# A change to a kernel

A Trainium2 kernel in raw Bass. Each change is traced through the code before it is run; then its result is given, and at the end why.

## The inputs

From the reference program:

~~~python
kernel_name = 'mk_flamingo_gated_d1_seqx_r4_28e059'
~~~

The reference program's inputs, by name, type and shape:

~~~text
x: float32 [16, 256, 512]
ctx_2048: float32 [16, 256, 512]
g_xattn: float32 [1]
g_ffn: float32 [1]
L0_xattn_time_decay: float32 [512]
L0_xattn_time_first: float32 [512]
L0_ffn_router: float32 [512, 8]
L0_ffn_w_up_gate: float32 [8, 512, 704]
L0_ffn_w_down: float32 [8, 352, 512]
L0_ffn_shared_w_up_gate: float32 [512, 2816]
L0_ffn_shared_w_down: float32 [1408, 512]
~~~

## The kernel

This version passes the check below. Parts that the changes do not touch are left out, as marked.

~~~python
from collections import namedtuple
from contextlib import ExitStack
import concourse.bass as bass
from concourse import mybir
F32, F16, U32 = mybir.dt.float32, mybir.dt.float16, mybir.dt.uint32
ALU, ACT, AX = mybir.AluOpType, mybir.ActivationFunctionType, mybir.AxisListType
P = 128
BATCH, STEPS, D = 16, 256, 512
KT = D // P
TILES = BATCH * STEPS // P
UNITS = BATCH
UT = STEPS // P
UN = UT * P
# ... lines 14 to 24 left out
JT = J // P
# ... lines 26 to 33 left out
FIRST_HELD = UNITS - HELD
HTILES = HELD * UT
SP_N = 3
LOOP = (1, 6)
STAGE_AT = {
    "stats_x": (-21, -16),
    "norm_k": (-19, -13),
    "turn_k": (-18, -12),
    "factors": (-16, -10),
    "turn_v": (-16, -10),
    "den": (-14, -9),
    "num": (-13, -8),
    "divide": (-12, -7),
    "turn_y": (-11, -6),
    "add_y": (-10, -5),
    "norm_x2": (-9, -4),
    "split_x": (-8, -3),
# ... lines 51 to 60 stand in the diff
            (1, 5): [9], (1, 7): [10]}
W_LOAD_AT = {(-2, 6): [4, 5], (-2, 9): [6, 7], (-1, 1): [8], (-1, 2): [9, 10]}
D_LOAD_AT = {(0, 3): range(0, 4), (0, 4): range(4, 8), (0, 5): range(8, JT)}
class Unit(namedtuple("Unit", "n i")):
    @property
    def v(self):
        return 2 * self.n + self.i
    @property
    def par(self):
        return self.i % 2
    @property
    def half(self):
        return self.n + self.i // 2
    @property
    def fixed(self):
        return isinstance(self.n, int)
    def shift(self, d):
        return Unit(self.n, self.i + d)
    def exists(self):
        return not self.fixed or 0 <= self.v < UNITS
    def tile(self, k):
        return UT * self.v + k
# ... lines 83 to 91 left out
LAST = [Route(GROUPS - 1, 14 * (GROUPS - 1), TILES - GT, UT), Route(GROUPS, 14 * (GROUPS - 1) + 12, TILES - UT, UT)]
# ... lines 93 to 97 left out
def build(nc, x, ctx_in, g_x, g_f, t_decay, t_first, router, w_ug, w_dn, s_ug, s_dn, out):
    es = ExitStack()
    with es:
# ... lines 101 to 104 left out
        def sem(name):
            return es.enter_context(nc.semaphore(name))
# ... lines 107 to 117 left out
        sU = wreg[:, 0:JT * 2048].rearrange("p (m g h k c) -> p m g h k c", m=JT, g=2, h=2, k=KT)
        sD = wreg[:, JT * 2048:JT * 3072].rearrange("p (j h c) -> p j h c", j=JT, h=2)
        hh = hreg[:, :].rearrange("p (u j h t) -> p u j h t", u=3, j=JT, h=2)
        ust = ([acc[:, (16 + 2 * m) * D:(18 + 2 * m) * D] for m in range(8)] +
               [hreg[:, HW + 2048 * r:HW + 2048 * (r + 1)].bitcast(F32) for r in range(2)] + [wsp[:, 0:1024]])
        ust = [t.rearrange("p (g k c) -> p g k c", g=2, k=KT) for t in ust]
# ... lines 124 to 166 left out
        assert fr[0] <= FIRST_HELD * UT * D
# ... lines 168 to 207 left out
        sp_waits = sem("sp_waits"); dve_waits = sem("dve_waits"); pool_waits = sem("pool_waits"); act_waits = sem("act_waits")
        tab_in = sem("tab_in"); tab_turned = sem("tab_turned")
        const_in = sem("const_in"); pmade = sem("pmade"); tabs = sem("tabs")
        exps = sem("exps"); consts = sem("consts"); rhi = sem("rhi"); rlo = sem("rlo")
        x_in = [[sem(f"x_in{p}{k}") for k in range(UT)] for p in range(2)]; v_in = [sem(f"v_in{r}") for r in range(2)]
        bn_done = [sem(f"bn{n}") for n in range(2)]; inv_done = [sem(f"inv{n}") for n in range(2)]
        k_norm = sem("k_norm"); k_turned = sem("k_turned"); v_turned = sem("v_turned"); v_used = sem("v_used")
        ek_ready = sem("ek_ready"); k2_ready = sem("k2_ready")
        d_used = sem("d_used"); scanned_d = sem("scanned_d"); summed_d = sem("summed_d"); nd_ready = sem("nd_ready")
        carried = sem("carried"); scanned = sem("scanned"); summed = sem("summed")
        rcp_done = sem("rcp_done"); y_done = sem("y_done"); y_turned = sem("y_turned"); x2_done = sem("x2_done")
        xln_ready = sem("xln_ready"); xhi_ready = sem("xhi_ready"); xlo_ready = sem("xlo_ready")
        xhl_stored = [sem(f"xhl_stored{r}") for r in range(2)]
        x_turned = [sem(f"x_turned{r}") for r in range(2)]
# ... lines 222 to 228 stand in the diff
        down_ready = sem("down_ready"); down_added = sem("down_added")
        rsteps = sem("rsteps"); pos_ready = sem("pos_ready"); diff_ready = sem("diff_ready"); wexp_ready = sem("wexp_ready")
        tr_steps = sem("tr_steps")
        slots_zeroed = sem("slots_zeroed"); zeros_made = sem("zeros_made"); slots_sent = sem("slots_sent")
        slots_back = sem("slots_back"); slots_turned = sem("slots_turned"); gidx_ready = sem("gidx_ready")
        eidx_ready = sem("eidx_ready")
        gathered = [sem(f"gathered{r}") for r in range(4)]
        xg_turned = [[sem(f"xg_turned{r}{t}") for t in range(2)] for r in range(2)]
        def pair_of(e, p):
            return e // 2 if isinstance(e, int) else (e - p) // 2
        def turn_done(e, p, j, t):
            q = EC * p + j
            return xg_turned[q % 2][t], 16 * (EC * pair_of(e, p) + q // 2 + 1)
        ew_in = [sem(f"ew_in{r}") for r in range(2)]
        ew_hi = sem("ew_hi"); ew_lo = sem("ew_lo")
        eup_ready = sem("eup_ready"); esilu_done = sem("esilu_done"); eh_ready = sem("eh_ready")
        ehhi_ready = sem("ehhi_ready"); ehlo_ready = sem("ehlo_ready")
        edown_ready = sem("edown_ready"); ostaged = sem("ostaged")
        rows_added = [sem(f"rows_added{r}") for r in range(2)]; stage_free = sem("stage_free"); moe_started = sem("moe_started")
        sums_in = sem("sums_in")
        combined = sem("combined"); out_stored = sem("out_stored")
# ... lines 250 to 264 left out
        def _(sp):
            def wait_alone(s, v):
                sp.wait_ge(s, v)
                sp.sem_inc(sp_waits, 1)
            def load_x(u, k):
                c = u.tile(k)
                sp.dma_start(acc_tile(c), x_rows[bass.ds(c * P, P), :]).then_inc(x_in[u.par][k], 16)
            def load_ctx(c, r):
                sp.dma_start(ctxb[r], ctx_rows[bass.ds(c * P, P), :]).then_inc(v_in[r], 16)
            def load_u(m):
                for g in range(2):
                    sp.dma_start(ust[m][:, g], ug_v[:, g, m]).then_inc(wu_in[m], 16)
            def load_d(j):
                sp.dma_start(dst[j], dn_v[:, j]).then_inc(wd_in[j], 16)
            def turn_and_store(u, k):
# ... lines 280 to 283 left out
                sp.dma_start_transpose(
                    xT[:, u.par, :, :, k * P:(k + 1) * P].rearrange("p h k t -> p (h k) t"), x16[k]).then_inc(x_turned[k], 16)
                sp.dma_start(xhl_d[bass.ds(c * P, P), :], x16[k]).then_inc(xhl_stored[k], 16)
            def start_sums(u):
                wait_alone(down_added, UT * u.v + UT)
                sp.dma_start(moe_d[bass.ds(u.v * UN, UN), :].rearrange("(j p) d -> p j d", p=P),
                             acc[:, bass.ds(u.v * UT * D, UT * D)].rearrange("p (j d) -> p j d", j=UT)).then_inc(moe_started, 16)
            def unit(u, first=0):
                for s in range(first, JT):
                    if s == 1 and not (u.fixed and not 2 <= u.v < FIRST_HELD + 2):
                        start_sums(u.shift(-2))
                    for v, k in tiles_at("turn_v", u, s):
                        if v.shift(1).exists():
                            wait_alone(v_turned, v.tile(k) + 1)
                            load_ctx(v.tile(k) + 2, k)
                    for m in W_LOAD_AT.get(key(u, s), ()):
                        load_u(m)
                    for v, k in tiles_at("split_x", u, s):
                        turn_and_store(v, k)
# ... lines 303 to 309 stand in the diff
                    if key(u, s) == (0, 7):
                        sp.wait_ge(pmade, PMADE)
                        sp.dma_start(moe_d[NTOK - HTILES * P:NTOK + 2 * P, :].rearrange("(p a) (b c) -> p (a b) c", p=P, c=P),
                                     zeros[:, :].unsqueeze(1).to_broadcast([P, (HTILES + 2) * KT, P])).then_inc(moe_started, 16)
            for k in range(UT):
                load_x(Unit(0, 0), k)
                load_ctx(k, k)
            load_u(0)
            for k in range(UT):
                load_x(Unit(0, 1), k)
            for m in range(1, 4):
                load_u(m)
            unit(Unit(0, -2), 1)
            for v in range(-1, 2):
                unit(Unit(0, v))
            with sp.Fori(*LOOP) as n:
                for i in range(2):
                    unit(Unit(n, i))
            for v in range(2 * LOOP[1], UNITS - 1):
                unit(Unit(0, v))
            def load_chunk(e, p, q):
                w = WCH * e + q
                r = (p + q) % 2
                if isinstance(e, int) and w < 2:
                    sp.wait_ge(xlo_ready, TILES)
                else:
                    wait_alone(ew_lo, w - 1)
                if q < 2 * KT:
                    k, g = q // 2, q % 2
                    src = w_ug[bass.ds(e, 1), k * P:(k + 1) * P, g * I:(g + 1) * I].rearrange("e k c -> (e k) c")
                    sp.dma_start(wst[r][:, 0:I], src).then_inc(ew_in[r], 16)
                else:
                    j = q - 2 * KT
                    src = w_dn[bass.ds(e, 1), j * P:j * P + IM[j], :].rearrange("e k c -> (e k) c")
                    sp.dma_start(wst[r][0:IM[j], :], src).then_inc(ew_in[r], 16)
            def turn_slots(e, p, j):
                cc = EC * e + j
                for t in range(2):
# ... lines 348 to 351 left out
                    sp.dma_start_transpose(
# ... lines 353 to 366 left out
            with sp.Fori(0, E // 2 - 1) as i:
# ... lines 368 to 371 left out
            for r in range(2):
                sp.wait_ge(rows_added[r], 16 * E * ET // 2)
            held = FIRST_HELD * UN
            sp.dma_start(sums, moe_d[held:NTOK, :].rearrange("(j p) d -> p j d", p=P)).then_inc(sums_in, 16)
            for lo in range(0, held, held // 2):
                sp.dma_start(out_rows[lo:lo + held // 2, :].rearrange("(p a) d -> p (a d)", p=P),
                             moe_d[lo:lo + held // 2, :].rearrange("(p a) d -> p (a d)", p=P)).then_inc(out_stored, 16)
            for c in range(FIRST_HELD * UT, TILES):
                sp.wait_ge(down_added, c + 1)
                sp.dma_start(out_rows[c * P:(c + 1) * P, :], acc[:, c * D:(c + 1) * D]).then_inc(out_stored, 16)
            sp.wait_ge(out_stored, 16 * (2 + HTILES))
            sp.wait_ge(moe_started, 16 * MOE_PARTS)
            for r in range(2):
                sp.wait_ge(xhl_stored[r], 16 * UNITS)
            sp.wait_ge(slots_sent, 16 * TOPK * TILES)
        @block.gpsimd
        def _(pool):
# ... lines 389 to 416 left out
            def inv_std(n, c):
                wait_alone(bn_done[n], 2 * c + 2)
                if not (isinstance(c, int) and c == 0):
                    wait_alone((k_norm, xhi_ready)[n], c)
                pool.tensor_scalar(ve[:, n:n + 1], mv[:, n, 1:2], EPS, None, ALU.add).then_inc(inv_done[n], 1)
                pool.wait_ge(inv_done[n], 3 * c + 1)
                pool.tensor_tensor(rstd[:, n:n + 1], ve[:, n:n + 1], mhalf[:, :], ALU.pow).then_inc(inv_done[n], 1)
                wait_alone(inv_done[n], 3 * c + 2)
                pool.tensor_scalar(nmr[:, n:n + 1], mv[:, n, 0:1], rstd[:, n:n + 1], -1.0, ALU.mult,
                                   ALU.mult).then_inc(inv_done[n], 1)
            def factors(c):
                first = isinstance(c, int) and c == 0
                if first:
                    pool.wait_ge(exps, 3)
                ekv = ek.rearrange("p (k t) -> p k t", k=KT)
                pool.wait_ge(ek_ready, c + 1)
                if not first:
                    pool.wait_ge(scanned, c)
                pool.tensor_tensor(scan_in[:, 1, :, 1:SEG], ekv, e12[:, 0, :].unsqueeze(2).to_broadcast([P, KT, P]),
                                   ALU.mult)
                if not first:
                    pool.wait_ge(y_done, c)
                pool.tensor_tensor(nd[:, 1], ekv, e12[:, 1, :].unsqueeze(2).to_broadcast([P, KT, P]),
                                   ALU.mult).then_inc(k2_ready, 1)
            def add_den(c):
                pool.wait_ge(d_used, c + 1)
                pool.wait_ge(scanned_d, c + 1)
                pool.tensor_tensor(nd[:, 1], nd[:, 1], scan_out[:, 1, :, 0:P], ALU.add).then_inc(summed_d, 1)
            def add_num(c):
                pool.wait_ge(scanned, c + 1)
                pool.tensor_tensor(nd[:, 0], nd[:, 0], scan_out[:, 0, :, 0:P], ALU.add).then_inc(summed, 1)
# ... lines 448 to 454 left out
            def split_up_lo(m):
                pool.wait_ge(wu_hi, m + 1)
                pool.tensor_tensor(sU[:, m, :, 1], ust[m], sU[:, m, :, 0], ALU.subtract).then_inc(wu_lo, 1)
            def split_down_lo(m):
                pool.wait_ge(wd_hi, m + 1)
                pool.tensor_tensor(sD[:, m, 1], dst[m], sD[:, m, 0], ALU.subtract).then_inc(wd_lo, 1)
            def hidden_lo(u, m):
# ... lines 462 to 464 left out
                pool.tensor_tensor(hh[:, u.par, m, 1, :], srng[:, r, :], hh[:, u.par, m, 0, :], ALU.subtract).then_inc(hlo_ready, 1)
            def unit(u, first=0):
                for s in range(first, JT):
# ... lines 468 to 471 left out
                    for v, k in tiles_at("factors", u, s):
                        factors(v.tile(k))
                    for v, k in tiles_at("den", u, s):
                        add_den(v.tile(k))
                    for v, k in tiles_at("num", u, s):
                        add_num(v.tile(k))
                    for v, k in tiles_at("add_y", u, s):
                        inv_std(1, v.tile(k))
                    for v, k in tiles_at("stats_x", u, s):
                        inv_std(0, v.tile(k))
                    for m in UP_LO_AT.get(key(u, s), ()):
                        split_up_lo(m)
                    for m in DN_LO_AT.get(key(u, s), ()):
                        split_down_lo(m)
                    if u.par == 0 and s > 7 and not (u.fixed and (u.v < 2 or u.v == UNITS - 2)):
                        for t in ((0,), (1,), (2, 3))[s - 8]:
                            send_slots(group_route(u.half - 1), t)
                    if u.fixed and u.v == UNITS - 3 and s == 10:
# ... lines 490 to 497 stand in the diff
                for i in range(2):
                    unit(Unit(n, i))
            for v in range(2 * LOOP[1], UNITS - 1):
                unit(Unit(0, v))
            for m in (JT - 2, JT - 1):
                hidden_lo(Unit(0, UNITS - 2), m)
            for r in LAST:
                for t in range(UT):
                    send_slots(r, t)
            pool.wait_ge(slots_sent, 16 * TOPK * TILES)
            pool.dma_start(tokt, slot_d[0:E * CAP, :].rearrange("(a b) o -> a b o", b=P)).then_inc(slots_back, 16)
            pool.wait_ge(gidx_ready, 3)
            for r in range(2):
                pool.wait_ge(xhl_stored[r], 16 * UNITS)
                pool.wait_ge(x_turned[r], 16 * UNITS)
# ... lines 513 to 553 left out
        def _(act):
# ... lines 555 to 572 left out
            def split_up_hi(m):
                act.wait_ge(wu_in[m], 32)
                act.activation(ust[m], ust[m], ACT.Copy, scale=WS).then_inc(wu_sc, 1)
                act.wait_ge(wu_sc, m + 1)
                act.activation(sU[:, m, :, 0], ust[m], ACT.Copy).then_inc(wu_hi, 1)
            def norm_k(c):
                if not (isinstance(c, int) and c == 0):
                    wait_alone(k_turned, c)
                wait_alone(inv_done[0], 3 * c + 3)
                act.activation(kbuf, acc_tile(c), ACT.Identity, bias=nmr[:, 0:1], scale=rstd[:, 0:1]).then_inc(k_norm, 1)
            def exp_k(c):
                act.wait_ge(k_turned, c + 1)
                if not (isinstance(c, int) and c == 0):
                    act.wait_ge(k2_ready, c)
                act.activation(ek, PT[:, :], ACT.Exp).then_inc(ek_ready, 1)
            def norm_x2(u, k):
                c = u.tile(k)
                if not (u.fixed and u.v == 0):
                    wait_alone(xlo_ready, c - 1)
                    wait_alone(xhl_stored[k], 16 * u.v)
                    wait_alone(x_turned[k], 16 * u.v)
                wait_alone(inv_done[1], 3 * c + 3)
                act.activation(xln[k], acc_tile(c), ACT.Identity, bias=nmr[:, 1:2], scale=rstd[:, 1:2]).then_inc(xln_ready, 1)
                act.activation(x16[k][:, 0:D], acc_tile(c), ACT.Identity, bias=nmr[:, 1:2],
                               scale=rstd[:, 1:2]).then_inc(xhi_ready, 1)
            def gate_factors():
                act.wait_ge(const_in, 16 * 3)
                act.activation(gates[:, 2:4], gates[:, 0:2], ACT.Tanh).then_inc(exps, 1)
                act.activation(rt_w[:, 0], rt_f[:, :, :], ACT.Copy, scale=WS).then_inc(rhi, 1)
# ... lines 602 to 604 left out
            def hidden_silu(u, m):
                n = JT * u.v + m
                r = m % SP_N
                act.wait_ge(up_ready, n + 1)
                free = ring_of(u, m)
                if free is not None:
                    act.wait_ge(hlo_ready, free)
                act.activation(srng[:, r, :], PU[r][:, 0:UN], ACT.Silu, scale=1.0 / WS).then_inc(silu_done, 1)
            def hidden_hi(u, m, buf):
                n = JT * u.v + m
                r = m % SP_N
                if m == 0:
# ... lines 617 to 623 stand in the diff
                        act.wait_ge(wd_lo, JT)
                        act.wait_ge(moe_started, 16 * MOE_PARTS)
                act.wait_ge(h_ready, n + 1)
                act.activation(hh[:, buf, m, 0, :], srng[:, r, :], ACT.Copy).then_inc(hhi_ready, 1)
            def buf_of(u):
                return 2 if u.fixed and u.v == UNITS - 1 else u.par
            def unit(u, first=0, also=None):
                for s in range(first, JT):
                    for v, k in tiles_at("norm_x2", u, s):
                        norm_x2(v, k)
                    for v, k in tiles_at("norm_k", u, s):
# ... lines 635 to 642 stand in the diff
                    elif u.par == 1 and s == 8 and not (u.fixed and u.v < 0):
                        exp_diff(group_route(u.half))
                    for m in UP_HI_AT.get(key(u, s), ()):
                        split_up_hi(m)
                    for m in DN_HI_AT.get(key(u, s), ()):
                        split_down_hi(m)
                    if not (u.fixed and u.v < 0):
                        if s > 0:
                            hidden_hi(u, s - 1, buf_of(u))
                        elif not (u.fixed and u.v == 0):
                            hidden_hi(u.shift(-1), JT - 1, u.shift(-1).par)
# ... lines 654 to 661 stand in the diff
                    unit(Unit(n, i))
            for v in range(2 * LOOP[1], UNITS - 1):
                unit(Unit(0, v))
            def weights_hi(e, p, q, half):
                r = (p + q) % 2
                act.wait_ge(ew_in[r], 16 * (WCH * half + (WCH * p + q) // 2 + 1))
                if q < 2 * KT:
                    act.activation(eU[p][:, q % 2, 0, q // 2], wst[r][:, 0:I], ACT.Copy, scale=WS).then_inc(ew_hi, 1)
                else:
                    j = q - 2 * KT
                    act.activation(eD[p][0:IM[j], j, 0], wst[r][0:IM[j], :], ACT.Copy, scale=WS).then_inc(ew_hi, 1)
            def expert_hidden(e, p, j, m):
# ... lines 674 to 700 left out
            unit(Unit(0, UNITS - 1), 0, lambda q: weights_hi(0, 0, q, 0))
            hidden_hi(Unit(0, UNITS - 1), JT - 1, 2)
# ... lines 703 to 710 left out
        def _(pe):
# ... lines 712 to 715 left out
            def turn_k(u, k):
                c = u.tile(k)
                pe.wait_ge(k_norm, c + 1)
                if not (u.fixed and u.v == 0):
                    pe.wait_ge(x2_done, c - 1)
                elif k == 1:
                    pe.wait_ge(ek_ready, 1)
                turn(PT, kbuf).then_inc(k_turned, 1)
            def turn_v(u, k):
                c = u.tile(k)
                if not (u.fixed and u.v == 0 and k == 0):
                    pe.wait_ge(v_used, c)
                else:
                    pe.wait_ge(exps, 3)
                pe.wait_ge(v_in[k], 16 * (u.v + 1))
                turn(PR, ctxb[k]).then_inc(v_turned, 1)
            def turn_y(u, k):
                c = u.tile(k)
                pe.wait_ge(y_done, c + 1)
                if u.fixed and u.v == UNITS - 1 and k == 1:
                    pe.wait_ge(x2_done, c)
                else:
                    pe.wait_ge(ek_ready, c + 2)
                turn(PT, nd[:, 0].rearrange("p k t -> p (k t)")).then_inc(y_turned, 1)
            def logits(u, k):
                c = u.tile(k)
                pe.wait_ge(x_turned[k], 16 * (u.v + 1))
                if isinstance(c, int) and c == 0:
                    pe.wait_ge(rlo, 1)
                else:
                    pe.wait_ge(logits_taken, c)
                if k == 1 and u.fixed and u.v == UNITS - 1:
                    pe.wait_ge(rsteps, LAST[0].base + LAST[0].pre + 1)
                elif k == 1 and u.par == 0 and not (u.fixed and u.v == 0):
                    r = group_route(u.half - 1)
                    pe.wait_ge(rsteps, r.base + r.pre + 1)
                for hl in range(2):
                    for kt in range(KT):
                        mm = pe.matmul(PL[:, 0:2 * E], xT[:, u.par, hl, kt, k * P:(k + 1) * P], rt_w[:, :, kt, :],
                                       start=(hl == 0 and kt == 0), stop=(hl == 1 and kt == KT - 1))
                mm.then_inc(logits_ready, 1)
            def positions(r, taken):
                pe.wait_ge(rsteps, r.base + r.pre)
                pe.wait_ge(logits_taken, taken)
                pe.matmul(PL[:, 0:r.nt * E], pref[:, 0, :], ohs[:, 0:r.nt, :], start=True, stop=False)
                pe.matmul(PL[:, 0:r.nt * E], pref[:, 1, :], ohx[:, 0:r.nt, :], start=False, stop=True).then_inc(pos_ready, 1)
            def up_pair(u, m, attend, attend_late):
                n = JT * u.v + m
                r = m % SP_N
                if m == 0:
# ... lines 766 to 772 stand in the diff
                done = 0
                for gu in range(2):
                    for kt in range(KT):
                        for a, b in ((0, 0), (0, 1), (1, 0)):
                            if done == 9:
                                attend()
                            if done == 18:
                                attend_late()
                            mm = pe.matmul(PU[r][:, gu * UN:(gu + 1) * UN], sU[:, m, gu, a, kt, :], xT[:, u.par, b, kt, :],
                                           start=(kt == 0 and a + b == 0), stop=(kt == KT - 1 and a == 1))
                            done += 1
                mm.then_inc(up_ready, 1)
            def turn_table():
                pe.wait_ge(slots_back, 16)
                pe.wait_ge(v_used, TILES)
                for n in range(2):
                    pe.transpose(PR[:, n * E * ET:(n + 1) * E * ET], tokt[:, :, n],
                                 ident[0:E * ET, 0:E * ET]).then_inc(slots_turned, 1)
            def down_block(u, j):
                if u.fixed and u.v == 0:
                    pe.wait_ge(wd_lo, j + 1)
                elif j == 0:
                    pe.wait_ge(down_added, UT * u.v)
                pe.wait_ge(hlo_ready, JT * u.v + j + 1)
                for t in range(UT):
# ... lines 798 to 802 left out
            def unit(u, first=0):
                for s in range(first, JT):
                    for v, k in tiles_at("turn_k", u, s):
                        turn_k(v, k)
                    def attend():
                        for v, k in tiles_at("turn_v", u, s):
                            turn_v(v, k)
                        for v, k in tiles_at("logits", u, s):
                            logits(v, k)
                        if u.fixed and u.v >= UNITS - 2:
                            if s == (7 if u.v == UNITS - 2 else 1):
                                positions(LAST[u.par], TILES - 1 + u.par)
                        elif u.par == 1 and s == 8 and not (u.fixed and u.v < 0):
                            positions(group_route(u.half), UT * u.v + 3)
# ... lines 817 to 829 stand in the diff
                            down_block(u.shift(-1), s)
# ... lines 831 to 838 stand in the diff
                    unit(Unit(n, i))
            for v in range(2 * LOOP[1], UNITS):
                unit(Unit(0, v))
            def up_chunk(e, p, j):
                cc = EC * e + j
                if j == 0:
                    pe.wait_ge(ew_lo, WCH * (e + 1))
                for t in range(2):
                    pe.wait_ge(*turn_done(e, p, j, t))
                for m in range(IT):
                    n = IT * cc + m
                    r = (p + j + m) % 2
# ... lines 851 to 853 left out
                    else:
                        pe.wait_ge(h_ready, JT * UNITS)
# ... lines 856 to 882 left out
            def held_down(u, t):
                PX = (PD, (PT, PR))[u % 2][t]
                if u == UNITS - 1:
                    pe.wait_ge(down_added, UT * (u - 2) + t + 1)
                buf = 2 if u == UNITS - 1 else u % 2
# ... lines 888 to 896 left out
            pe.wait_ge(down_added, FIRST_HELD * UT)
# ... lines 898 to 904 left out
            for u in range(FIRST_HELD + 1, UNITS):
                if u % 2 == 0:
                    pe.wait_ge(ostaged, ET * E)
                for t in range(UT):
                    held_down(u, t)
        @block.vector
        def _(dve):
# ... lines 912 to 914 left out
            def decay_table():
                dve.wait_ge(exps, 2)
                dve.tensor_copy(decay[:, :, 3:SEG], decay[:, :, 2].unsqueeze(2).to_broadcast([P, KT, SEG - 3])).then_inc(tabs, 1)
                dve.tensor_copy(decay[:, :, 1], decay[:, :, 2]).then_inc(tabs, 1)
                dve.memset(decay[:, :, 0], 0.0).then_inc(tabs, 1)
                dve.memset(lt[:, :], 0.0).then_inc(tabs, 1)
                dve.memset(topv[:, :], 0.0).then_inc(tabs, 1)
                dve.wait_ge(tabs, TABS - 1)
            def gate_table():
                dve.wait_ge(exps, 4)
                dve.tensor_scalar(gates[:, 0:1], gates[:, 3:4], 1.0 / (WS * HS), None, ALU.mult).then_inc(tabs, 1)
                dve.wait_ge(rhi, 1)
                dve.scalar_tensor_tensor(out=rt_w[:, 1], in0=rt_f[:, :, :], scalar=WS, in1=rt_w[:, 0],
                                         op0=ALU.mult, op1=ALU.subtract).then_inc(rlo, 1)
                dve.wait_ge(tabs, TABS)
# ... lines 930 to 938 left out
            def stats_x(u, k):
                wait_alone(x_in[u.par][k], 16 * (u.half + 1))
                stats(u.tile(k), 0)
            def den(u, k):
                c = u.tile(k)
                v = PR[:, :].rearrange("p (k t) -> p k t", k=KT)
                dve.wait_ge(k2_ready, c + 1)
                if k == 0:
                    dve.memset(scan_in[:, :, :, 0], 0.0).then_inc(carried, 1)
                    dve.memset(nd[:, 1, :, 0], 1.0).then_inc(nd_ready, 1)
                else:
                    dve.wait_ge(scanned, c)
                    dve.tensor_copy(scan_in[:, :, :, 0], scan_out[:, :, :, P]).then_inc(carried, 1)
                    dve.sem_inc(nd_ready, 1)
                dve.wait_ge(v_turned, c + 1)
                dve.wait_ge(nd_ready, c + 1)
                if not (u.fixed and u.v == 0 and k == 0):
                    dve.wait_ge(y_turned, c)
                dve.tensor_tensor(nd[:, 0], v, nd[:, 1], ALU.mult).then_inc(d_used, 1)
                dve.wait_ge(carried, c + 1)
                if not (u.fixed and u.v == 0 and k == 0):
                    dve.wait_ge(summed, c)
                dve.tensor_tensor_scan(scan_out[:, 1].rearrange("p k s -> p (k s)"), decay.rearrange("p k s -> p (k s)"),
                                       scan_in[:, 1].rearrange("p k s -> p (k s)"), 0.0, ALU.mult, ALU.add).then_inc(scanned_d, 1)
            def num(u, k):
                c = u.tile(k)
                v = PR[:, :].rearrange("p (k t) -> p k t", k=KT)
                dve.tensor_tensor(scan_in[:, 0, :, 1:SEG], v, scan_in[:, 1, :, 1:SEG], ALU.mult).then_inc(v_used, 1)
                dve.wait_ge(v_used, c + 1)
                dve.tensor_tensor_scan(scan_out[:, 0].rearrange("p k s -> p (k s)"), decay.rearrange("p k s -> p (k s)"),
                                       scan_in[:, 0].rearrange("p k s -> p (k s)"), 0.0, ALU.mult, ALU.add).then_inc(scanned, 1)
            def divide(c):
                wait_alone(summed_d, c + 1)
                dve.reciprocal(nd[:, 1], nd[:, 1]).then_inc(rcp_done, 1)
                dve.wait_ge(rcp_done, c + 1)
                dve.wait_ge(summed, c + 1)
                dve.tensor_tensor(nd[:, 0], nd[:, 0], nd[:, 1], ALU.mult).then_inc(y_done, 1)
            def add_y(c):
                dve.wait_ge(y_turned, c + 1)
                dve.scalar_tensor_tensor(out=acc_tile(c), in0=PT[:, :], scalar=gates[:, 2:3], in1=acc_tile(c),
                                         op0=ALU.mult, op1=ALU.add).then_inc(x2_done, 1)
                wait_alone(x2_done, c + 1)
                stats(c, 1)
            def split_x(u, k):
                c = u.tile(k)
                dve.wait_ge(xln_ready, c + 1)
                dve.wait_ge(xhi_ready, c + 1)
                dve.tensor_tensor(x16[k][:, D:2 * D], xln[k], x16[k][:, 0:D], ALU.subtract).then_inc(xlo_ready, 1)
            def choose_experts(c):
                dve.wait_ge(logits_ready, c + 1)
                dve.tensor_reduce(lt[:, :], PL[:, 0:2 * E].rearrange("p (n e) -> p e n", n=2), AX.X, ALU.add).then_inc(logits_taken, 1)
                wait_alone(logits_taken, c + 1)
                dve.max(top8[:, :], lt[:, :]).then_inc(top_steps, 1)
                wait_alone(top_steps, 4 * c + 1)
                dve.max_index(top8i[:, :], top8[:, :], lt[:, :]).then_inc(top_steps, 1)
# ... lines 994 to 999 stand in the diff
                dve.wait_ge(silu_done, n + 1)
                dve.scalar_tensor_tensor(out=srng[:, r, :], in0=PU[r][:, UN:2 * UN], scalar=HS / WS, in1=srng[:, r, :],
                                         op0=ALU.mult, op1=ALU.mult).then_inc(h_ready, 1)
            def hidden_lo(u, m, buf):
                n = JT * u.v + m
                r = m % SP_N
                dve.wait_ge(hlo_ready, n)
                dve.wait_ge(hhi_ready, n + 1)
                dve.tensor_tensor(hh[:, buf, m, 1, :], srng[:, r, :], hh[:, buf, m, 0, :], ALU.subtract).then_inc(hlo_ready, 1)
            def slot_indices():
                dve.wait_ge(slots_turned, 2)
# ... lines 1011 to 1026 left out
            def route_choices(r):
                wait_alone(top_steps, 4 * (r.c0 + r.nt))
                vg, tg, nt = chosen(topv, r), chosen(topi, r), r.nt
                dve.tensor_tensor(wexp[:, 0, 0:nt], vg[:, 1], vg[:, 0], ALU.subtract).then_inc(diff_ready, 1)
# ... lines 1031 to 1050 left out
            def address_slots(r):
# ... lines 1052 to 1063 left out
                tstep(r, 8, dve.tensor_tensor(sl, sl, tr, ALU.subtract))
# ... lines 1065 to 1071 left out
            def unit(u, first=0, also=None):
                for s in range(first, JT):
                    if not (u.fixed and u.v < 0):
# ... lines 1075 to 1077 left out
                        if u.fixed and u.v == UNITS - 1 and s >= 2:
                            hidden_lo(u, s - 2, 2)
                    if s == 0 and not (u.fixed and not 2 <= u.v < FIRST_HELD + 2):
                        for t in range(UT):
                            add_down(UT * (u.v - 2) + t, t, PD)
                    for v, k in tiles_at("add_y", u, s):
                        add_y(v.tile(k))
                    for v, k in tiles_at("choose", u, s):
                        if k == 1 and not (u.fixed and u.v == UNITS - 1):
                            choose_experts(v.tile(k))
                    if u.fixed and u.v == UNITS - 1 and s == 0:
                        choose_experts(TILES - 1)
                    for v, k in tiles_at("stats_x", u, s):
                        stats_x(v, k)
                    for v, k in tiles_at("split_x", u, s):
                        split_x(v, k)
# ... lines 1094 to 1106 stand in the diff
                    if u.fixed and u.v >= UNITS - 2:
                        if s == (5 if u.v == UNITS - 2 else 0):
                            route_choices(LAST[u.par])
                        if s == (8 if u.v == UNITS - 2 else 1):
                            route_slots(LAST[u.par])
                    elif u.par == 1 and not (u.fixed and u.v < 0):
                        if s == 7:
                            route_choices(group_route(u.half))
                        if s == 9:
                            take_positions(group_route(u.half))
                            if u.fixed and u.v == UNITS - 3:
                                count_slots(group_route(u.half))
                                address_slots(group_route(u.half))
                    elif not (u.fixed and u.v < 2):
                        if s == 5:
                            count_slots(group_route(u.half - 1))
                        if s == 7:
# ... lines 1124 to 1131 stand in the diff
                    unit(Unit(n, i))
            for v in range(2 * LOOP[1], UNITS - 1):
                unit(Unit(0, v))
            def weights_lo(e, p, q):
                w = WCH * e + q
                r = (p + q) % 2
                dve.wait_ge(ew_hi, w + 1)
                if q < 2 * KT:
                    dve.scalar_tensor_tensor(out=eU[p][:, q % 2, 1, q // 2], in0=wst[r][:, 0:I], scalar=WS,
                                             in1=eU[p][:, q % 2, 0, q // 2], op0=ALU.mult, op1=ALU.subtract).then_inc(ew_lo, 1)
                else:
                    j = q - 2 * KT
                    dve.scalar_tensor_tensor(out=eD[p][0:IM[j], j, 1], in0=wst[r][0:IM[j], :], scalar=WS,
                                             in1=eD[p][0:IM[j], j, 0], op0=ALU.mult, op1=ALU.subtract).then_inc(ew_lo, 1)
            def expert_hidden(e, p, j, m):
# ... lines 1147 to 1153 left out
                dve.tensor_tensor(eh[0:M, (p + j) % 2, m, 1, :], esr[r][0:M, :], eh[0:M, (p + j) % 2, m, 0, :],
                                  ALU.subtract).then_inc(ehlo_ready, 1)
# ... lines 1156 to 1165 left out
            unit(Unit(0, UNITS - 1), 0, lambda q: weights_lo(0, 0, q))
            end = Unit(0, UNITS - 1)
# ... lines 1168 to 1179 left out
            for t in range(HTILES):
                c = FIRST_HELD * UT + t
                dve.tensor_tensor(acc_tile(c), sums[:, t], acc_tile(c), ALU.add).then_inc(combined, 1)
            dve.wait_ge(combined, HTILES)
            for c in range(FIRST_HELD * UT, TILES):
                add_down(c, c % UT, (PD, (PT, PR))[c // UT % 2])
# ... lines 1186 to 1200 left out
~~~

## The check

Each version is built for the chip and then run in the instruction-level simulator with its race detector on. The run must end, and the outputs must be finite and agree with the reference within bounds. A version can fail by a data race, a semaphore race, a deadlock, NaN or inf, wrong values, a read of memory that it has not written, or a refusal by the build. The simulator fills memory that was never written with NaN and refuses most reads of bytes that still belong to an earlier tile.

## Change 1, to the kernel above

~~~diff
--- before.py
+++ after.py
@@ -51,10 +51,8 @@
     "logits": (-6, -1),
     "choose": (-6, 1),
 }
-UP_HI_AT = {(-2, 5): [0], (-2, 7): [1], (-2, 8): [2], (-2, 10): [3], (-1, 1): [4], (-1, 4): [5], (-1, 5): [6],
-            (-1, 6): [7], (-1, 9): [8], (-1, 10): [9], (0, 1): [10]}
-UP_LO_AT = {(-2, 7): [0], (-2, 9): [1], (-1, 2): [2], (-1, 4): [3], (-1, 5): [4], (-1, 9): [5], (-1, 10): [6],
-            (0, 0): [7], (0, 2): [8], (0, 4): [9], (0, 5): [10]}
+UP_HI_AT = {(0, 0): [9], (0, 1): [10]}
+UP_LO_AT = {(0, 0): [7], (0, 2): [8], (0, 4): [9], (0, 5): [10]}
 DN_HI_AT = {(0, 5): [0], (0, 6): [1], (0, 7): [2], (0, 9): [3], (0, 10): [4, 5], (1, 0): [6], (1, 1): [7],
             (1, 3): [8], (1, 5): [9], (1, 6): [10]}
 DN_LO_AT = {(0, 7): [0], (0, 8): [1], (0, 9): [2], (0, 10): [3], (1, 0): [4, 5], (1, 2): [6, 7], (1, 4): [8],
@@ -222,7 +220,7 @@
         logits_ready = sem("logits_ready"); logits_taken = sem("logits_taken"); top_steps = sem("top_steps")
         wu_in = [sem(f"wu_in{r}") for r in range(JT)]
         wd_in = [sem(f"wd_in{r}") for r in range(JT)]
-        wu_sc = sem("wu_sc"); wu_hi = sem("wu_hi"); wu_lo = sem("wu_lo")
+        wu_sc = sem("wu_sc"); wu_hi = sem("wu_hi"); wu_lo = sem("wu_lo"); wu_lo0 = sem("wu_lo0")
         wd_sc = sem("wd_sc"); wd_hi = sem("wd_hi"); wd_lo = sem("wd_lo")
         up_ready = sem("up_ready"); silu_done = sem("silu_done"); h_ready = sem("h_ready")
         hhi_ready = sem("hhi_ready"); hlo_ready = sem("hlo_ready")
@@ -303,7 +301,8 @@
                         if v.shift(2).exists():
                             if u.fixed and u.v in (1, 2):
                                 sp.wait_ge(wd_lo, 5 if u.v == 1 and k == 0 else 6 if u.v == 1 else JT)
-                                sp.wait_ge(wu_lo, JT)
+                                sp.wait_ge(wu_lo0, 1)
+                                sp.wait_ge(wu_lo, JT - 1)
                             load_x(v.shift(2), k)
                     for j in D_LOAD_AT.get(key(u, s), ()):
                         load_d(j)
@@ -490,8 +489,29 @@
                         send_slots(group_route(u.half), 0)
                     if u.fixed and u.v == UNITS - 2 and s in (0, 2, 4):
                         send_slots(group_route(u.half - 1), 1 + s // 2)
-            unit(Unit(0, -2), 1)
-            for v in range(-1, 2):
+            def prologue():
+                inv_std(0, 0)
+                factors(0)
+                inv_std(0, 1)
+                add_den(0)
+                add_num(0)
+                split_up_lo(1)
+                factors(1)
+                inv_std(0, 2)
+                add_den(1)
+                add_num(1)
+                inv_std(1, 0)
+                split_up_lo(2)
+                inv_std(1, 1)
+                factors(2)
+                inv_std(0, 3)
+                split_up_lo(3)
+                add_den(2)
+                add_num(2)
+                for m in range(4, 7):
+                    split_up_lo(m)
+            prologue()
+            for v in range(2):
                 unit(Unit(0, v))
             pool.wait_ge(slots_zeroed, 16)
             with pool.Fori(*LOOP) as n:
@@ -617,7 +637,7 @@
                     if u.fixed and u.v == 0:
                         act.wait_ge(slots_zeroed, 16)
                     elif u.fixed and u.v == 1:
-                        act.wait_ge(wu_lo, JT)
+                        act.wait_ge(wu_lo, JT - 1)
                     elif buf < 2:
                         act.wait_ge(down_ready, UT * (u.v - 1))
                     else:
@@ -635,8 +655,6 @@
                         norm_k(v.tile(k))
                     for v, k in tiles_at("turn_k", u, s):
                         exp_k(v.tile(k))
-                        if v.fixed and v.v == 0 and k == 0:
-                            gate_factors()
                     if u.fixed and u.v >= UNITS - 2:
                         if s == (6 if u.v == UNITS - 2 else 1):
                             exp_diff(LAST[u.par])
@@ -654,8 +672,27 @@
                         hidden_silu(u, s)
                         if also is not None:
                             also(s)
-            unit(Unit(0, -2), 1)
-            for v in range(-1, 2):
+            def prologue():
+                norm_k(0)
+                exp_k(0)
+                gate_factors()
+                split_up_hi(0)
+                norm_k(1)
+                exp_k(1)
+                split_up_hi(1)
+                norm_k(2)
+                split_up_hi(2)
+                exp_k(2)
+                norm_x2(Unit(0, 0), 0)
+                split_up_hi(3)
+                norm_x2(Unit(0, 0), 1)
+                norm_k(3)
+                split_up_hi(4)
+                exp_k(3)
+                for m in range(5, 9):
+                    split_up_hi(m)
+            prologue()
+            for v in range(2):
                 unit(Unit(0, v))
             with act.Fori(*LOOP) as n:
                 for i in range(2):
@@ -766,7 +803,7 @@
                     for k in range(UT):
                         pe.wait_ge(x_turned[k], 16 * (u.v + 1))
                 if u.fixed and u.v == 0:
-                    pe.wait_ge(wu_lo, m + 1)
+                    pe.wait_ge(*((wu_lo, m) if m else (wu_lo0, 1)))
                 free = ring_of(u, m)
                 if free is not None:
                     pe.wait_ge(h_ready, free)
@@ -817,13 +854,9 @@
                     def attend_late():
                         for v, k in tiles_at("turn_y", u, s):
                             turn_y(v, k)
-                    if u.fixed and u.v < 0:
-                        attend()
-                        attend_late()
-                    else:
-                        if u.fixed and u.v == UNITS - 1 and s == JT - 1:
-                            turn_table()
-                        up_pair(u, s, attend, attend_late)
+                    if u.fixed and u.v == UNITS - 1 and s == JT - 1:
+                        turn_table()
+                    up_pair(u, s, attend, attend_late)
                     if s > 0 and not (u.fixed and not 1 <= u.v <= FIRST_HELD):
                         down_block(u.shift(-1), s - 1)
                         if s == JT - 1:
@@ -831,8 +864,20 @@
             pe.wait_ge(pmade, PMADE)
             pe.wait_ge(tab_in, 32)
             pe.transpose(PR[:, 0:2 * KT], tab_rows, ident[0:2 * KT, 0:2 * KT]).then_inc(tab_turned, 1)
-            unit(Unit(0, -2), 1)
-            for v in range(-1, 2):
+            def prologue():
+                first, second = Unit(0, 0), Unit(0, 1)
+                for k in range(UT):
+                    turn_k(first, k)
+                    turn_v(first, k)
+                turn_y(first, 0)
+                turn_k(second, 0)
+                turn_y(first, 1)
+                logits(first, 0)
+                turn_v(second, 0)
+                turn_k(second, 1)
+                logits(first, 1)
+            prologue()
+            for v in range(2):
                 unit(Unit(0, v))
             with pe.Fori(*LOOP) as n:
                 for i in range(2):
@@ -994,6 +1039,9 @@
                 dve.wait_ge(top_steps, 4 * c + 2)
                 dve.tensor_copy(topv[:, bass.ds(2 * c, 2)], top8[:, 0:2]).then_inc(top_steps, 1)
                 dve.tensor_copy(topi[:, bass.ds(2 * c, 2)], top8i[:, 0:2]).then_inc(top_steps, 1)
+            def split_first_lo():
+                dve.wait_ge(wu_hi, 1)
+                dve.tensor_tensor(sU[:, 0, :, 1], ust[0], sU[:, 0, :, 0], ALU.subtract).then_inc(wu_lo0, 1)
             def hidden(u, m):
                 n = JT * u.v + m
                 r = m % SP_N
@@ -1094,13 +1142,9 @@
                     for v, k in tiles_at("divide", u, s):
                         divide(v.tile(k))
                     for v, k in tiles_at("den", u, s):
-                        if v.fixed and v.v == 0 and k == 0:
-                            decay_table()
                         den(v, k)
                     for v, k in tiles_at("num", u, s):
                         num(v, k)
-                        if v.fixed and v.v == 0 and k == 0:
-                            gate_table()
                     for v, k in tiles_at("choose", u, s):
                         if k == 0:
                             choose_experts(v.tile(k))
@@ -1124,8 +1168,31 @@
                             address_slots(group_route(u.half - 1))
                     if also is not None:
                         also(s)
-            unit(Unit(0, -2), 1)
-            for v in range(-1, 2):
+            def prologue():
+                first, second = Unit(0, 0), Unit(0, 1)
+                for k in range(UT):
+                    stats_x(first, k)
+                decay_table()
+                den(first, 0)
+                num(first, 0)
+                gate_table()
+                split_first_lo()
+                divide(0)
+                stats_x(second, 0)
+                den(first, 1)
+                num(first, 1)
+                add_y(0)
+                divide(1)
+                split_x(first, 0)
+                add_y(1)
+                choose_experts(0)
+                stats_x(second, 1)
+                split_x(first, 1)
+                den(second, 0)
+                num(second, 0)
+                divide(2)
+            prologue()
+            for v in range(2):
                 unit(Unit(0, v))
             with dve.Fori(*LOOP) as n:
                 for i in range(2):
~~~

### Trace

1. Hunks in order.
 - `UP_HI_AT`/`UP_LO_AT` keep hi 9, 10 and lo 7–10. The rest moves to prologues.
 - A semaphore `wu_lo0` is added.
 - SP's x load waits `wu_lo0>=1` and `wu_lo>=JT-1`.
 - Pool, ACT, PE and DVE replace units -2 and -1 with explicit `prologue()` lists.
 - ACT `hidden_hi` at unit 1 waits `wu_lo>=JT-1`.
 - `gate_factors`, `decay_table` and `gate_table` move out of `unit`.
 - PE `up_pair` waits `wu_lo0>=1` for m=0, else `wu_lo>=m`. The branch for negative units goes.
 - DVE gains `split_first_lo`, writing `sU[:, 0, :, 1]` from `ust[0]`.

2. Are the lists complete? JT=11 (`D_LOAD_AT` ends `range(8, JT)`, `UP_HI_AT` ended at 10). A stage of unit 0 runs at its offset and one of unit 1 at offset+11, so every negative time belongs in the prologue.
 - Unit 0: all stages, except choose k=1 at +1.
 - Unit 1: stats -10, -5; norm_k -8, -2; turn_k -7, -1; factors, turn_v, den, num and divide for k=0 only (-5, -5, -3, -2, -1); turn_y at 0 stays in unit 0.
 - The lists hold Pool `inv_std(0,0..3)`, `inv_std(1,0..1)`, factors/den/num 0–2; ACT norm_k and exp_k 0–3, norm_x2 0–1; PE turn_k 0–3, turn_v 0–2, turn_y 0–1, logits 0–1; DVE stats 0–3, den/num/divide 0–2, add_y 0–1, split_x 0–1, choose 0.
 Nothing is lost or doubled. SP still runs `unit(Unit(0, -2), 1)` and -1.

3. `wu_lo` counts. Pool now splits 1–6 in its prologue and 7–10 in unit 0, ten increments, `JT - 1`. Slice m is the m-th increment, so `(wu_lo, m)` is exact: m=1 needs 1, m=7 needs 7 (Pool at s=0), m=10 needs 10 (s=5). `split_up_lo(m)` still waits `wu_hi >= m + 1`, and ACT still splits in order 0–8, then 9, 10, so `wu_sc >= m + 1` stays right. A consumer of `wu_lo` in an unprinted line cannot be checked.

4. The new operation. `dve.wait_ge(wu_hi, 1)` follows ACT's second pass, which itself waited `wu_sc`, so both `ust[0]` (scaled in place) and `sU[:, 0, :, 0]` are complete. Both operands are SBUF tensors taken over the full partition range, shaped (g,k,c), as Pool used. PE reads slice 0 after `wu_lo0>=1`, which carries ACT's hi write through DVE's wait. `wu_lo0` has one incrementer, so no mixed waits. SP's later x loads into acc take both counters, so reuse of `ust[0]` stays ordered.

5. Could ACT at unit 1 overwrite `ust[8]`/`ust[9]` in hreg early? `wu_lo>=10` means slices 1–10 are split; slice 0 lives in acc. Covered.

6. Deadlock, first tile.
 - DVE stats 0; Pool `inv_std(0,0)`; ACT `norm_k(0)`; PE `turn_k` 0; ACT `exp_k(0)` needs only `k_turned` 1.
 - `gate_factors` follows, feeding `exps`/`rhi`; Pool `factors(0)` gives `k2_ready` 1.
 - PE `turn_v` 0 needs `exps` 3, raised before or in `gate_factors`.
 - DVE den 0 and num 0 run; `gate_table` needs `exps` 4 and `rhi`; then `split_first_lo` needs `wu_hi` 1, and ACT's `split_up_hi(0)` comes directly after `gate_factors`, its load `load_u(0)` issued at SP's start. No dependence on DVE's next line, so no cycle.

7. Pool places `split_up_lo(1)` before `factors(1)`. It needs `wu_hi` 2, hence ACT `norm_k(1)` (`inv_done[0]>=6`, Pool's earlier `inv_std(0,1)`) and `exp_k(1)` (`k_turned` 2, `k2_ready` 1). PE `turn_k` 1 needs `k_norm` 2 and `ek_ready` 1. All lie upstream.

8. PE swaps: `turn_v` 1 now precedes `turn_y` 0. It needs `v_used>=1` from num 0, which needs no `turn_y`; that same count protects PR, since den 0's read was earlier in DVE's FIFO. `turn_y` 0 then needs `y_done` 1 and `ek_ready` 2; divide 0 needs `summed_d` 1 and `summed` 1, both raised before Pool's split. It closes.

9. DVE second tile: den 1 wants `k2_ready` 2 (Pool `factors(1)`: `ek_ready` 2, `scanned` 1, `y_done` 1), `v_turned` 2 and `y_turned>=1`. None waits on `add_y(0)`, which now comes after num 1. PE `turn_k` 2 waits `x2_done>=1`, which add_y 0 gives. PT therefore keeps y0 until it is read.
 Divide 1 needs Pool `add_den(1)`, behind `inv_std(0,2)`: `bn_done[0]>=6` comes from `stats_x(second, 0)`, ahead of den 1.

10. `turn_y` 1 now precedes logits 0. It needs `y_done` 2 and `ek_ready>=3`. ACT `exp_k(2)` needs `k_turned` 3 (`turn_k` 2, earlier on PE) and `k2_ready` 2, and stands before `norm_x2`. Then `norm_x2` tile 0 needs `inv_done[1]>=3`: Pool `inv_std(1,0)`, after `add_num(1)`. DVE `split_x(first, 0)`, `add_y(1)`, then choose 0 waits logits 0, which waits `x_turned[0]`; SP reaches that turn after only `v_turned` 1 and 2. The chain runs.

11. Pool `inv_std(0,3)` needs `bn_done[0]>=8` from `stats_x(second, 1)`, after choose 0, which needs nothing later on Pool. `split_up_lo(3)` needs `wu_hi` 4, after `norm_x2` tile 0. DVE `split_x(first, 1)` needs `inv_done[1]>=6`, before `inv_std(0,3)` on Pool. Den 2 needs `factors(2)` (`ek_ready` 3, `scanned` 2, `y_done` 2) and `turn_v` 2, which follows logits 0; its context load followed `v_turned` 1. PE logits 1 needs `logits_taken` 1 and the second x turn, which SP issues after `v_turned` 3. Satisfied.

12. ACT tail: `split_up_hi(4..8)` need loads that SP releases by `v_turned` 2 at latest. `exp_k(3)` needs `turn_k` 3 (`x2_done` 2) and `k2_ready` 3. Unit 0's `turn_y` of tile 2 asks `ek_ready` 4 and `y_done` 3, both finished in the prologues.

13. Does the swap of statistics, `stats_x(second, 0)` ahead of `add_y(0)`, clash? The body of `stats` is left out; its `mv[:, n]` and `bn_done[n]` are per n, and both calls are on DVE. Within each n the tile order 0, 1, 2, 3 is unchanged, so `2 * c + 2` still matches.

14. Weighing. Arithmetic per element is unchanged except for the engine computing slice 0's low part, a subtraction of the same operands. The riskiest new access is PE's read of `sU[:, 0]`, closed by `pe.wait_ge(*((wu_lo, m) if m else (wu_lo0, 1)))` with DVE's `wu_hi` wait. No cycle was found in the new orders. The forecast is a pass; the remaining doubt is in unprinted consumers and the body of `stats`.

Verdict before the run: it passes the check (chance of passing: 90 in 100).

### Result

The version passed the check. It also gave the right result on a Trainium2 chip.

## Why change 1 passed

A near version deadlocked:

~~~text
DeadlockException: Deadlock detected!
simulate(): machine quiescent with 8 timeline(s) still parked — deadlock:
  Core 0: DVE waits for PE, PE waits for ACT, ACT waits for DVE.
  The program has branches, so an instruction said to be still to come may never run.
  Core 0: DVE is stuck at I-10217 (TensorReduce, kernel.py:1033): logits_ready (Sem147) is 1 and must be >= 2. PE I-4753 (Matmult, kernel.py:791) would add 1, but comes 48 instructions after I-4702, where PE is stuck; 13 more instructions would add to it.
[cut]
~~~

From that version to this one:

~~~diff
--- before.py
+++ after.py
@@ -876,4 +876,5 @@
                 turn_v(second, 0)
                 turn_k(second, 1)
+                logits(first, 1)
             prologue()
             for v in range(2):
~~~

The easiest place to break it was completeness: the prologue lists replace two units whose work came from `tiles_at`, so one dropped call leaves a semaphore short. `"logits": (-6, -1)` puts tile 1's logits before time 0, while `"choose": (-6, 1)` leaves its reader in the kept `unit(Unit(0, 0))` at s=1. The line that keeps it right is `logits(first, 1)`, last in PE's `prologue()`.

The near version lacked only that line. DVE stopped at the TensorReduce of `choose_experts`, where `dve.wait_ge(logits_ready, c + 1)` for c=1 needs 2 and the count is 1. PE's next add is, by the printed schedule, tile 2's logits (-6+11, s=5 of unit 0). The message shows PE stuck 48 instructions before a Matmult that would add 1, waiting for ACT, which waits for DVE; the exact PE and ACT waits are cut. Even had PE got there, tile 2 does `pe.wait_ge(logits_taken, c)` with c=2, and that increment belongs to the stuck DVE instruction.

The rule comes from the code and the message: each wait value counts calls, so every negative-time call must occur once, ahead of its reader in each queue. With the line present, tile 1's logits need `logits_taken` 1 and the second x turn, both upstream. `wu_lo0` and `wu_lo` likewise have matched counts.

The trace in hindsight. Step 2 decided it: it laid out the negative times and found logits 0–1 on PE with choose k=1 left at +1, and step 11 closed tile 1's waits. The pass settles step 3's doubt over unprinted `wu_lo` consumers and step 13's over the left-out `stats` body, for this run. Step 6's `exps` count of 3, "raised before or in `gate_factors`", rested partly on unprinted lines. The trace did not name the missing-call deadlock as the main risk; its closing weighed the `sU[:, 0]` read instead.

To carry over. When a generated warm-up schedule is unrolled into hand-written per-engine lists, tick off each stage and tile with a negative time exactly once per engine, and check each reader left in the loop against the count its writer's list now supplies.
